# A change to a kernel

A Trainium2 kernel in raw Bass. Each change is traced through the code before it is run; then its result is given, and at the end why.

## The inputs

From the reference program:

~~~python
kernel_name = 'mk_adj_ffn_d2_adj_r2_f294c9'
~~~

The reference program's inputs, by name, type and shape:

~~~text
x: float32 [4096, 128]
adj: int32 [4096, 4096]
L0_gnn_W: float32 [128, 128]
L0_gnn_b: float32 [128]
L0_gnn_a: float32 [128, 1]
L0_ffn_gate_w: float32 [128, 16]
L0_ffn_gate_b: float32 [16]
L0_ffn_w1: float32 [16, 128, 256]
L0_ffn_w2: float32 [16, 128, 256]
L0_ffn_w3: float32 [16, 256, 128]
L1_gnn_W: float32 [128, 128]
L1_gnn_b: float32 [128]
L1_ffn_router_w: float32 [32, 128]
L1_ffn_router_b: float32 [32]
L1_ffn_W1: float32 [32, 128, 32]
L1_ffn_b1: float32 [32, 32]
L1_ffn_W2: float32 [32, 32, 128]
L1_ffn_b2: float32 [32, 128]
~~~

## The kernel

This version passes the check below. Parts that the changes do not touch are left out, as marked.

~~~python
from contextlib import ExitStack
import concourse.bass as bass
from concourse import mybir
ALU = mybir.AluOpType
ACT = mybir.ActivationFunctionType
AX = mybir.AxisListType
F32 = mybir.dt.float32
BF16 = mybir.dt.bfloat16
F16 = mybir.dt.float16
F8 = mybir.dt.float8e4
I32 = mybir.dt.int32
U32 = mybir.dt.uint32
U8 = mybir.dt.uint8
RMAX = bass.bass_isa.ReduceOp.max
ds = bass.ds
P = 128
F8_ONE = 56
EPS = 1e-5
SHIFT = 64.0
# ... lines 20 to 25 stand in the diff
        self.eng, self.sem, self.base, self.n = eng, sem, base, 0
    def then(self, ins):
        ins.then_inc(self.sem, 1)
        self.n += 1
    def wait(self):
        self.eng.wait_ge(self.sem, self.base + self.n)
def over(ap, shape, axis):
    return ap.unsqueeze(axis).to_broadcast(shape)
def build(nc, x, adj_t, g0_w, g0_b, g0_a, gate_w, gate_b, w1, w2, w3, g1_wt, g1_b,
          router_wt, router_b, f_w1, f_b1, f_w2, f_b2, out):
    N, D = x.shape
    NB = N // P
    E0, _, H0 = w1.shape
    E1 = router_wt.shape[1]
    H1 = f_w1.shape[1] // E1
    HC0 = H0 // P
    TOP = 2
    TILES = N * TOP // P + E0
    ROWS = TILES * P
    EH1 = E1 * H1
    KC1 = EH1 // P
# ... lines 47 to 54 stand in the diff
        def ps(name, shape, dt, ctx=whole):
            return ctx.enter_context(nc.psum_tensor(name, shape, dt))
        def sem(name):
            return whole.enter_context(nc.semaphore(name))
        equal_one = sb("equal_one", [P, NB, N], U8)
# ... lines 60 to 73 stand in the diff
            v.then(dve.reciprocal(t, root))
            v.wait()
            v.then(dve.tensor_tensor(t, t, var, ALU.mult))
            v.wait()
            v.then(dve.tensor_tensor(t, t, root, ALU.add))
            v.wait()
            v.then(dve.reciprocal(r, t))
            v.wait()
            v.then(dve.tensor_scalar(r, r, 2.0, None, ALU.mult))
        def row_norms(dve, v, var_ready, root_ready, arrived=None):
            Q = NB // 4
            for q in range(4):
                if arrived:
                    dve.wait_ge(arrived[q], 16)
                with dve.Fori(0, Q) as c:
                    dve.bn_stats(stats[:, ds(c + q * Q, 1), :], xs[:, ds(c + q * Q, 1), :]).then_inc(v.sem, 1)
            v.n += NB
            v.wait()
# ... lines 92 to 94 left out
            v.wait()
            v.then(dve.tensor_scalar(mean[:, :], mean[:, :], 0.5, None, ALU.mult))
            v.then(dve.tensor_tensor(tmp[2][:, :], tmp[2][:, :], tmp[2][:, :], ALU.mult))
            v.wait()
            v.then(dve.scalar_tensor_tensor(out=tmp[3][:, :], in0=tmp[2][:, :], scalar=D / 4.0, in1=tmp[3][:, :],
                                            op0=ALU.mult, op1=ALU.add))
            v.wait()
            dve.tensor_scalar(tmp[0][:, :], tmp[3][:, :], 1.0 / D, EPS, ALU.mult, ALU.add).then_inc(var_ready, 1)
            dve.wait_ge(root_ready, 1)
            inverse_root(dve, v, rstd[:, :], tmp[0][:, :], tmp[1][:, :], tmp[2][:, :])
            v.wait()
        attend_ctx = ExitStack()
        parts = sb("parts", [P, NB, V3], BF16, attend_ctx)
        with ExitStack() as ctx:
            G = 4
# ... lines 110 to 116 stand in the diff
            ha = sb("ha", [P, G, D], F32, ctx)
            values = sb("values", [P, NB, PART], F32, ctx)
            score = sb("score", [P, NB], F32, ctx)
            hsum = sb("hsum", [P, NB], F32, ctx)
            top = sb("top", [P, 2], F32, ctx)
            ps_t = ps("ps_t", [P, 2, G * P], F32, ctx)
            ps_v = ps("ps_v", [P, 2, G * D], F32, ctx)
            x_in = [sem(f"x_in{i}") for i in range(4)]
            w_in, zeroed, cleared = sem("w_in"), sem("zeroed"), sem("cleared")
            ids_ready, ids_zero = sem("ids_ready"), sem("ids_zero")
            v_a, var_ready, root_ready = sem("v_a"), sem("var_ready"), sem("root_ready")
            xn_ready, xt_ready, xt_copied = sem("xn_ready"), sem("xt_ready"), sem("xt_copied")
            val_ready, val_copied, hb_ready, h_ready = sem("val_ready"), sem("val_copied"), sem("hb_ready"), sem("h_ready")
            h_free = sem("h_free")
            local_top, all_top, weight_ready, high_ready, mid_ready = sem("local_top"), sem("all_top"), sem("weight_ready"), sem("high_ready"), sem("mid_ready")
            bias_ready = sem("bias_ready")
            with nc.Block() as block:
                @block.sync
                def _(sp):
                    q = NB // 4
                    for i in range(4):
                        sp.dma_start(xs[:, i * q:(i + 1) * q, :],
                                     x[i * q * P:(i + 1) * q * P, :].rearrange("(c p) d -> p c d", p=P)).then_inc(x_in[i], 16)
# ... lines 140 to 153 stand in the diff
                @block.scalar
                def _(act):
# ... lines 156 to 164 stand in the diff
                        for k in range(2):
                            g = i * 2 + k
                            act.wait_ge(xt_ready, g + 1)
                            act.activation(xnt[:, k, :], ps_t[:, k, :], ACT.Copy).then_inc(xt_copied, 1)
                            act.wait_ge(val_ready, g + 1)
                            act.activation(values[:, ds(g * G, G), 0:D],
                                           ps_v[:, k, :].rearrange("p (c d) -> p c d", c=G), ACT.Copy).then_inc(val_copied, 1)
                            act.wait_ge(hb_ready, g + 1)
                            act.activation(h[:, k, :, :], h[:, k, :, :], ACT.Tanh).then_inc(h_ready, 1)
                    act.wait_ge(bias_ready, 1)
                    act.activation(values[:, :, D], score[:, :], ACT.Exp, bias=top[:, 0:1]).then_inc(weight_ready, 1)
                    act.wait_ge(high_ready, 1)
                    act.activation(parts[:, :, 0:PART], values[:, :, :], ACT.Copy).then_inc(high_ready, 1)
                    act.wait_ge(mid_ready, 1)
                    act.activation(parts[:, :, PART:2 * PART], values[:, :, :], ACT.Copy).then_inc(mid_ready, 1)
                    act.wait_ge(cleared, 16)
# ... lines 181 to 187 stand in the diff
                            pe.wait_ge(xn_ready, g + 1)
                            for c in range(G):
                                t = pe.transpose(ps_t[:, k, c * P:(c + 1) * P], xn[:, k, c, :], ident[:, :])
                            t.then_inc(xt_ready, 1)
                            pe.wait_ge(xt_copied, g + 1)
                            for c in range(G):
                                m = pe.matmul(ps_v[:, k, c * D:(c + 1) * D], xnt[:, k, c * P:(c + 1) * P], w_sb[:, :],
                                              start=True, stop=True)
                            m.then_inc(val_ready, 1)
                @block.vector
# ... lines 198 to 203 stand in the diff
                    STEPS = 1
                    with dve.Fori(0, NB // G // 2) as i:
                        for k in range(2):
# ... lines 207 to 213 left out
                            dve.tensor_tensor(h[:, k, :, :], values[:, ds(g * G, G), 0:D],
                                              over(b_bc[:, :], [P, G, D], 1), ALU.add).then_inc(hb_ready, 1)
                            dve.wait_ge(h_ready, g + 1)
# ... lines 217 to 219 left out
                            dve.wait_ge(v_a, g * STEPS + (base + 1))
                            dve.tensor_reduce(score[:, ds(g * G, G)], ha[:, :, :], AX.X, ALU.add).then_inc(h_free, 1)
# ... lines 222 to 225 left out
                    dve.tensor_scalar(top[:, 0:1], top[:, 1:2], -1.0, SHIFT, ALU.mult, ALU.add).then_inc(bias_ready, 1)
                    dve.wait_ge(weight_ready, 1)
                    v.then(dve.tensor_scalar(hsum[:, :], hsum[:, :], 0.0, None, ALU.not_equal))
                    v.wait()
                    v.then(dve.tensor_tensor(values[:, :, D], values[:, :, D], hsum[:, :], ALU.mult))
                    v.wait()
                    dve.wait_ge(val_copied, NB // G)
                    dve.tensor_tensor(values[:, :, 0:D], values[:, :, 0:D],
                                      values[:, :, D:PART].to_broadcast([P, NB, D]), ALU.mult).then_inc(high_ready, 1)
# ... lines 235 to 238 left out
        with ExitStack() as ctx:
# ... lines 240 to 248 left out
            UN = 6
            NH = 2 * NB
            with nc.Block() as block:
# ... lines 252 to 256 left out
                def _(sp):
                    for j in range(NST):
                        load(sp, j, j % NST, None)
                    with sp.Fori(0, NH // NST - 1) as i:
                        for s in range(NST):
                            load(sp, i * NST + (s + NST), s, i * NST + (s + 1))
                    for j in range(NH // NST * NST, NH):
                        load(sp, j, j % NST, j - NST + 1)
                @block.tensor
                def _(pe):
                    with pe.Fori(0, NB // 2) as i:
                        for k in range(2):
                            b = i * 2 + k
                            pe.wait_ge(mask_ready, b * 2 + 2)
                            pe.wait_ge(agg_free, b + 1)
                            pe.ldweights(ident16[:, :], tile_position=(0, 0))
                            for c in range(NB):
                                m = pe.matmul(ps_a[:, k, 0:V3], mask[k][:, c * P:(c + 1) * P].bitcast(F8), parts[:, c, :],
                                              start=(c == 0), stop=(c == NB - 1))
                            m.then_inc(agg_ready, 1)
                @block.vector
                def _(dve):
# ... lines 279 to 285 left out
                    def finish(b, k, n):
# ... lines 287 to 294 left out
                        row = xs[:, ds(b, 1), :].rearrange("p a d -> p (a d)")
# ... lines 296 to 314 left out
                def _(pool):
                    pool.wait_ge(agg_ready, NB)
                @block.scalar
                def _(act):
                    act.wait_ge(agg_ready, NB)
        attend_ctx.close()
# ... lines 321 to 326 stand in the diff
            gb = sb("gb", [P, E0], F32, ctx)
            falling = sb("falling", [P, E0], F32, ctx)
            tile_edge = sb("tile_edge", [P, NB], F32, ctx)
            tile_no = sb("tile_no", [1, TILES], F32, ctx)
            logit = sb("logit", [P, NB, E0], F32, ctx)
# ... lines 332 to 337 left out
            best = [sb(f"best{k}", [P, NB], F32, ctx) for k in range(TOP)]
            which = sb("which", [P, NB], F32, ctx)
# ... lines 340 to 345 left out
            texp = sb("texp", [1, TILES], F32, ctx)
            ps_t = ps("ps_t2", [P, 2, G * P], F32, ctx)
            ps_l = ps("ps_l", [P, NB * E0], F32, ctx)
            ps_rank = ps("ps_rank", [P, E0 * NB], F32, ctx)
            ps_count = ps("ps_count", [P, E0 * NB], F32, ctx)
# ... lines 351 to 357 stand in the diff
                    sp.dma_start(gw[:, :], gate_w).then_inc(gate_in, 16)
                    sp.dma_start(gb[:, :], gate_b.partition_broadcast(P)).then_inc(gate_in, 16)
                @block.gpsimd
                def _(pool):
                    exact = dict(allow_small_or_imprecise_dtypes=True)
                    pool.iota(falling[:, :], pattern=[[-1, E0]], base=E0, channel_multiplier=0, **exact).then_inc(iotas, 1)
                    pool.iota(tile_edge[:, :], pattern=[[P, NB]], base=0, channel_multiplier=0, **exact).then_inc(iotas, 1)
                    pool.iota(tile_no[:, :], pattern=[[1, TILES]], base=0, channel_multiplier=0, **exact).then_inc(iotas, 1)
                    pool.memset(keep[:, :, :], 1.0).then_inc(iotas, 1)
# ... lines 367 to 378 stand in the diff
                    act.activation(tmp[1][:, :], tmp[0][:, :], ACT.Sqrt).then_inc(root_ready, 1)
                    with act.Fori(0, NB // G // 2) as i:
                        for k in range(2):
                            act.wait_ge(xt_ready, i * 2 + (k + 1))
                            act.activation(xnt[:, k, :], ps_t[:, k, :], ACT.Copy).then_inc(xt_copied, 1)
                    act.wait_ge(gap_ready, 1)
                    act.activation(gates[:, 1, :], tmp[0][:, :], ACT.Exp).then_inc(ratio_ready, 1)
                @block.tensor
                def _(pe):
                    pe.wait_ge(gate_in, 32)
                    for g in range(NB // G):
                        k = g % 2
                        pe.wait_ge(xn_ready, g + 1)
                        for c in range(G):
                            t = pe.transpose(ps_t[:, k, c * P:(c + 1) * P], xn[:, g * G + c, :], ident[:, :])
                        t.then_inc(xt_ready, 1)
                        pe.wait_ge(xt_copied, g + 1)
                        for c in range(G):
                            b = g * G + c
# ... lines 398 to 403 stand in the diff
                    pe.matmul(ps_count[:, :], ones16[:, :], rhs, start=True, stop=True).then_inc(count_ready, 1)
                @block.vector
                def _(dve):
                    v = Steps(dve, v_c)
                    row_norms(dve, v, var_ready, root_ready)
                    with dve.Fori(0, NB // G) as g:
                        for c in range(G):
                            b = g * G + c
                            n = dve.tensor_scalar(xn[:, ds(b, 1), :].rearrange("p a d -> p (a d)"),
                                                  xs[:, ds(b, 1), :].rearrange("p a d -> p (a d)"),
# ... lines 414 to 420 stand in the diff
                                             over(gb[:, :], S3, 1), ALU.add))
                    v.wait()
                    for k in range(TOP):
                        v.then(dve.tensor_reduce(best[k][:, :], logit[:, :, :], AX.X, ALU.max))
                        v.wait()
                        v.then(dve.tensor_tensor(pick[:, :, :], logit[:, :, :], over(best[k][:, :], S3, 2), ALU.is_ge))
                        v.wait()
                        v.then(dve.tensor_tensor(pick[:, :, :], pick[:, :, :], over(falling[:, :], S3, 1), ALU.mult))
                        v.wait()
                        v.then(dve.tensor_reduce(which[:, :], pick[:, :, :], AX.X, ALU.max))
                        v.wait()
                        v.then(dve.tensor_tensor(hot[k][:, :, :], over(falling[:, :], S3, 1), over(which[:, :], S3, 2), ALU.is_equal))
                        v.wait()
                        if k == 0:
                            v.then(dve.scalar_tensor_tensor(out=logit[:, :, :], in0=hot[0][:, :, :], scalar=TOPK_LOW,
                                                            in1=logit[:, :, :], op0=ALU.mult, op1=ALU.add))
                            v.wait()
                    dve.tensor_tensor(both[:, :, :].rearrange("p e b -> p b e"), hot[0][:, :, :], hot[1][:, :, :], ALU.add)\
                       .then_inc(both_ready, 1)
                    dve.tensor_tensor(tmp[0][:, :], best[1][:, :], best[0][:, :], ALU.subtract).then_inc(gap_ready, 1)
                    dve.wait_ge(ratio_ready, 1)
                    v.then(dve.tensor_scalar(tmp[1][:, :], gates[:, 1, :], 1.0, None, ALU.add))
                    v.wait()
                    v.then(dve.reciprocal(gates[:, 0, :], tmp[1][:, :]))
                    v.wait()
                    v.then(dve.tensor_tensor(gates[:, 1, :], gates[:, 1, :], gates[:, 0, :], ALU.mult))
                    dve.wait_ge(count_ready, 1)
                    v.then(dve.tensor_tensor_scan(upto[:, :, :].rearrange("p e b -> p (e b)"), keep[:, :, :].rearrange("p e b -> p (e b)"),
                                                  ps_count[:, :], 0.0, ALU.mult, ALU.add))
                    v.wait()
                    v.then(dve.tensor_tensor(over_edge[:, :, :], upto[:, :, NB - 1:NB].to_broadcast([P, E0, NB]),
                                             over(tile_edge[:, :], [P, E0, NB], 1), ALU.is_gt))
                    v.wait()
# ... lines 454 to 456 left out
                    v.wait()
                    v.then(dve.tensor_tensor_scan(cum[:, :], ones_e[:, :], ntiles[:, :], 0.0, ALU.mult, ALU.add))
                    v.wait()
                    v.then(dve.tensor_tensor(first_row[:, :], cum[:, :], ntiles[:, :], ALU.subtract))
                    v.wait()
# ... lines 462 to 464 left out
                    v.wait()
                    v.then(dve.tensor_tensor(place[:, :, :], place[:, :, :], over(first_row[:, :], [P, E0, NB], 2), ALU.add))
                    v.wait()
                    for k in range(TOP):
                        v.then(dve.tensor_tensor(pick[:, :, :], hot[k][:, :, :], place[:, :, :].rearrange("p e b -> p b e"), ALU.mult))
# ... lines 470 to 476 stand in the diff
                    v.then(dve.tensor_reduce(texp[:, :], past[:, :, :], AX.X, ALU.add))
# ... lines 478 to 507 stand in the diff
                for s in range(UN):
                    step(s, s, s)
                with eng.Fori(1, TILES // UN) as i:
                    for j in range(UN):
# ... lines 512 to 617 stand in the diff
            with nc.Block() as block:
# ... lines 619 to 631 stand in the diff
                    act.activation(tmp[1][:, :], tmp[0][:, :], ACT.Sqrt).then_inc(root_ready, 1)
                    Q = NB // 4
                    for q in range(4):
                        c = slice(q * Q, (q + 1) * Q)
                        act.wait_ge(xn_ready, (q + 1) * Q)
                        act.activation(parts2[:, c, 0:D], xn[:, c, :], ACT.Copy).then_inc(high_ready, 1)
                @block.vector
# ... lines 639 to 649 stand in the diff
                    v.wait()
                    base = v.n
# ... lines 652 to 661 left out
                    for q in range(4):
                        c = slice(q * Q, (q + 1) * Q)
                        dve.wait_ge(high_ready, q + 1)
                        v.then(dve.tensor_tensor(parts2[:, c, D:2 * D], xn[:, c, :], parts2[:, c, 0:D], ALU.subtract))
        with ExitStack() as ctx:
# ... lines 667 to 686 left out
            xn = sb("xn3", [P, 2, 2, D], F16, ctx)
# ... lines 688 to 711 left out
            stored = [sem(f"stored_m{i}") for i in range(2)]
# ... lines 713 to 723 left out
            def runs(known, lag):
                return known is None or 0 <= known - lag < NB
            def has(known, lag, before):
                return known is None or known - lag >= before
            with nc.Block() as block:
                @block.sync
                def _(sp):
                    for n in wide:
                        sp.dma_start(raw[n][:, :], source[n]).then_inc(w_in, 16)
                    sp.dma_start(rb[:, :], router_b.partition_broadcast(P)).then_inc(w_in, 16)
                    sp.dma_start(fb1[:, :], f_b1).then_inc(w_in, 16)
                    def step(u, k, known):
                        if runs(known, 3):
                            sp.wait_ge(fin_ready, u - 2)
                            sp.dma_start(out.rearrange("(b p) d -> b p d", p=P)[ds(u - 3, 1), :, :].rearrange("b p d -> p (b d)"),
                                         fin[:, 1 - k, :]).then_inc(stored[1 - k], 16)
                    in_steps(sp, step)
                    sp.wait_ge(stored[0], NB // 2 * 16)
                    sp.wait_ge(stored[1], NB // 2 * 16)
                @block.gpsimd
                def _(pool):
# ... lines 745 to 751 left out
                    pool.affine_select(out=flat, in_=flat, compare_op=ALU.is_ge, fill=0.0, base=0,
                                       pattern=[[1, EH1]], channel_multiplier=-H1).then_inc(const_ready, 1)
                    pool.wait_ge(const_ready, 3)
                    pool.affine_select(out=flat, in_=flat, compare_op=ALU.is_gt, fill=0.0, base=H1,
                                       pattern=[[-1, EH1]], channel_multiplier=H1).then_inc(const_ready, 1)
# ... lines 757 to 765 left out
                def _(act):
# ... lines 767 to 807 left out
                def _(pe):
                    THREE = ((0, 0), (0, 1), (1, 0))
# ... lines 810 to 885 left out
                def _(dve):
# ... lines 887 to 892 left out
                    def step(u, k, known):
# ... lines 894 to 924 left out
                        if runs(known, 1):
                            row = xs[:, ds(u - 1, 1), :].rearrange("p a d -> p (a d)")
# ... lines 927 to 962 left out
                    def stored_upto(u, k, known):
                        if known is not None:
                            return (known - 3) // 2 * 16
                        return (u - k) * 8 + (k - 3) // 2 * 16
# ... lines 967 to 992 left out
        args.append(nc.dram_tensor(name, v.shape, mybir.dt.from_np(v.dtype), kind="ExternalInput").ap())
# ... lines 994 to 997 left out
~~~

## The check

Each version is built for the chip and then run in the instruction-level simulator with its race detector on. The run must end, and the outputs must be finite and agree with the reference within bounds. A version can fail by a data race, a semaphore race, a deadlock, NaN or inf, wrong values, a read of memory that it has not written, or a refusal by the build. The simulator fills memory that was never written with NaN and refuses most reads of bytes that still belong to an earlier tile.

## Change 1, to the kernel above

~~~diff
--- before.py
+++ after.py
@@ -20,6 +20,7 @@
 S_X = 4096.0
 S_W = 256.0
 S_H = 64.0
+S_E = 16.0
 NEVER = 2.0 ** 100
 class Steps:
     def __init__(self, eng, sem, base=0):
@@ -47,8 +48,11 @@
     V3 = 3 * (D + 1)
     V2 = 2 * D + 1
     PART = D + 1
-    sorted_x = nc.dram_tensor("sorted_x", (ROWS, D), F32).ap()
-    sorted_y = nc.dram_tensor("sorted_y", (ROWS, D), F32).ap()
+    HALF_ROW = D // 2
+    ROW = D + 2
+    NOWHERE = TOP * N
+    sorted_x = nc.dram_tensor("sorted_x", (ROWS, ROW), F32).ap()
+    expert_rows = nc.dram_tensor("expert_rows", (TOP * N, D), F32).ap()
     with ExitStack() as whole:
         def sb(name, shape, dt, ctx=whole):
             return ctx.enter_context(nc.sbuf_tensor(name, shape, dt))
@@ -60,14 +64,13 @@
         xs = sb("xs", [P, NB, D], F32)
         ident = sb("ident", [P, P], F32)
         ident16 = sb("ident16", [P, P], F16)
-        before = sb("before", [P, P], BF16)
-        ones16 = sb("ones16", [P, P], BF16)
         stats = sb("stats", [P, NB, 6], F32)
         mean = sb("mean", [P, NB], F32)
         rstd = sb("rstd", [P, NB], F32)
         tmp = [sb(f"tmp{i}", [P, NB], F32) for i in range(4)]
         pos = sb("pos", [P, TOP, NB], U32)
         gates = sb("gates", [P, TOP, NB], F32)
+        row_ids = sb("row_ids", [P, TOP, NB], U32)
         tile_w12 = sb("tile_w12", [1, TILES], I32)
         tile_w3 = sb("tile_w3", [1, TILES], I32)
         def inverse_root(dve, v, r, var, root, t):
@@ -110,7 +113,7 @@
             w_sb = sb("w_sb", [P, D], F32, ctx)
             b_bc = sb("b_bc", [P, D], F32, ctx)
             a_bc = sb("a_bc", [P, D], F32, ctx)
-            zeros = sb("zeros", [P, D], F32, ctx)
+            zeros = sb("zeros", [P, ROW], F32, ctx)
             xn = sb("xn", [P, 2, G, D], F32, ctx)
             xnt = sb("xnt", [P, 2, G * P], F32, ctx)
             h = sb("h", [P, 2, G, D], F32, ctx)
@@ -140,14 +143,10 @@
                 @block.gpsimd
                 def _(pool):
                     pool.memset(ident[:, :], 0.0).then_inc(ids_zero, 1)
-                    pool.memset(before[:, :], 1.0).then_inc(ids_zero, 1)
-                    pool.memset(ones16[:, :], 1.0).then_inc(ids_zero, 1)
-                    pool.wait_ge(ids_zero, 3)
+                    pool.wait_ge(ids_zero, 1)
                     pool.affine_select(out=ident[:, :], in_=ident[:, :], compare_op=ALU.not_equal, fill=1.0,
                                        base=0, pattern=[[-1, P]], channel_multiplier=1).then_inc(ids_ready, 1)
-                    pool.affine_select(out=before[:, :], in_=before[:, :], compare_op=ALU.is_gt, fill=0.0,
-                                       base=0, pattern=[[1, P]], channel_multiplier=-1).then_inc(ids_ready, 1)
-                    pool.wait_ge(ids_ready, 2)
+                    pool.wait_ge(ids_ready, 1)
                     pool.tensor_copy(ident16[:, :], ident[:, :]).then_inc(ids_ready, 1)
                     pool.wait_ge(local_top, 1)
                     pool.partition_all_reduce(top[:, 1:2], top[:, 0:1], P, RMAX).then_inc(all_top, 1)
@@ -156,9 +155,9 @@
                     act.dma_start(w_sb[:, :], g0_w).then_inc(w_in, 16)
                     act.dma_start(b_bc[:, :], g0_b.partition_broadcast(P)).then_inc(w_in, 16)
                     act.dma_start(a_bc[:, :], g0_a.rearrange("d a -> (a d)").partition_broadcast(P)).then_inc(w_in, 16)
-                    act.wait_ge(zeroed, 1)
+                    act.wait_ge(zeroed, 2)
                     act.dma_start(sorted_x.rearrange("(t p) d -> p t d", p=P),
-                                  over(zeros[:, :], [P, TILES, D], 1)).then_inc(cleared, 16)
+                                  over(zeros[:, :], [P, TILES, ROW], 1)).then_inc(cleared, 16)
                     act.wait_ge(var_ready, 1)
                     act.activation(tmp[1][:, :], tmp[0][:, :], ACT.Sqrt).then_inc(root_ready, 1)
                     with act.Fori(0, NB // G // 2) as i:
@@ -181,7 +180,7 @@
                 @block.tensor
                 def _(pe):
                     pe.wait_ge(w_in, 48)
-                    pe.wait_ge(ids_ready, 3)
+                    pe.wait_ge(ids_ready, 2)
                     with pe.Fori(0, NB // G // 2) as i:
                         for k in range(2):
                             g = i * 2 + k
@@ -198,6 +197,8 @@
                 def _(dve):
                     v = Steps(dve, v_a)
                     dve.memset(zeros[:, :], 0.0).then_inc(zeroed, 1)
+                    dve.wait_ge(zeroed, 1)
+                    dve.memset(zeros[:, D:D + 1].bitcast(U32), NOWHERE).then_inc(zeroed, 1)
                     row_norms(dve, v, var_ready, root_ready, x_in)
                     base = v.n
                     dve.wait_ge(w_in, 48)
@@ -321,6 +322,8 @@
         with ExitStack() as ctx:
             G = 4
             TOPK_LOW = -3e38
+            before = sb("before", [P, P], BF16, ctx)
+            ones16 = sb("ones16", [P, P], BF16, ctx)
             xn = sb("xn_rows", [P, NB, D], F32, ctx)
             xnt = sb("xnt_r", [P, 2, G * P], F32, ctx)
             gw = sb("gw", [P, E0], F32, ctx)
@@ -351,7 +354,7 @@
             v_c, var_ready, root_ready = sem("v_c"), sem("var_ready2"), sem("root_ready2")
             gate_in, xn_ready, xt_ready, xt_copied = sem("gate_in"), sem("xn_ready2"), sem("xt_ready2"), sem("xt_copied2")
             iotas, logit_ready, gap_ready, ratio_ready = sem("iotas"), sem("logit_ready"), sem("gap_ready"), sem("ratio_ready")
-            both_ready, count_ready, pos_ready, scattered = sem("both_ready"), sem("count_ready"), sem("pos_ready"), sem("scattered")
+            both_ready, count_ready = sem("both_ready"), sem("count_ready")
             with nc.Block() as block:
                 @block.sync
                 def _(sp):
@@ -367,12 +370,14 @@
                     pool.memset(ones_e[:, :], 1.0).then_inc(iotas, 1)
                     pool.wait_ge(iotas, 5)
                     pool.memset(keep[:, :, 0:1], 0.0).then_inc(iotas, 1)
-                    pool.wait_ge(pos_ready, 2)
-                    for c in range(NB):
-                        for k in range(TOP):
-                            pool.indirect_dma_start(out=sorted_x, out_offset=bass.IndirectOffsetOnAxis(ap=pos[:, k, c:c + 1], axis=0),
-                                                    in_=xn[:, c, :], in_offset=None).then_inc(scattered, 16)
-                    pool.wait_ge(scattered, 16 * TOP * NB)
+                    pool.memset(before[:, :], 1.0).then_inc(iotas, 1)
+                    pool.memset(ones16[:, :], 1.0).then_inc(iotas, 1)
+                    pool.wait_ge(iotas, 8)
+                    pool.affine_select(out=before[:, :], in_=before[:, :], compare_op=ALU.is_gt, fill=0.0,
+                                       base=0, pattern=[[1, P]], channel_multiplier=-1).then_inc(iotas, 1)
+                    pool.iota(row_ids[:, :, :].rearrange("p k b -> p (k b)"), pattern=[[P, TOP * NB]], base=0,
+                              channel_multiplier=1).then_inc(iotas, 1)
+                    pool.wait_ge(iotas, 10)
                 @block.scalar
                 def _(act):
                     act.wait_ge(var_ready, 1)
@@ -398,6 +403,7 @@
                             m = pe.matmul(ps_l[:, b * E0:(b + 1) * E0], xnt[:, k, c * P:(c + 1) * P], gw[:, :],
                                           start=True, stop=True)
                         m.then_inc(logit_ready, 1)
+                    pe.wait_ge(iotas, 10)
                     pe.wait_ge(both_ready, 1)
                     rhs = both[:, :, :].rearrange("p e b -> p (e b)")
                     pe.matmul(ps_rank[:, :], before[:, :], rhs, start=True, stop=True)
@@ -414,7 +420,7 @@
                                                   mean[:, ds(b, 1)], rstd[:, ds(b, 1)], ALU.subtract, ALU.mult)
                         n.then_inc(xn_ready, 1)
                     S3 = [P, NB, E0]
-                    dve.wait_ge(iotas, 6)
+                    dve.wait_ge(iotas, 10)
                     dve.wait_ge(gate_in, 32)
                     dve.wait_ge(logit_ready, NB // G)
                     v.then(dve.tensor_tensor(logit[:, :, :], ps_l[:, :].rearrange("p (b e) -> p b e", e=E0),
@@ -470,7 +476,7 @@
                         v.wait()
                         v.then(dve.tensor_reduce(best[k][:, :], pick[:, :, :], AX.X, ALU.add))
                         v.wait()
-                        dve.tensor_copy(pos[:, k, :], best[k][:, :]).then_inc(pos_ready, 1)
+                        v.then(dve.tensor_copy(pos[:, k, :], best[k][:, :]))
                     S = [1, TILES, E0]
                     v.then(dve.tensor_tensor(past[:, :, :], over(tile_no[:, :], S, 2), over(cum[0:1, :], S, 1), ALU.is_ge))
                     v.wait()
@@ -478,30 +484,95 @@
                     v.wait()
                     v.then(dve.tensor_scalar(texp[:, :], texp[:, :], float(E0 - 1), None, ALU.min))
                     v.wait()
-                    v.then(dve.tensor_scalar(tile_w12[:, :], texp[:, :], float(2 * H0), None, ALU.mult))
-                    v.then(dve.tensor_scalar(tile_w3[:, :], texp[:, :], float(HC0 * D), None, ALU.mult))
-                    v.wait()
+                    v.then(dve.tensor_scalar(tile_w12[:, :], texp[:, :], float(4 * H0), None, ALU.mult))
+                    v.then(dve.tensor_scalar(tile_w3[:, :], texp[:, :], float(2 * HC0 * D), None, ALU.mult))
+                    v.then(dve.tensor_scalar(rstd[:, :], rstd[:, :], S_X, None, ALU.mult))
+                    v.wait()
+        expert_ctx = ExitStack()
+        w12 = sb("w12", [P, E0, 2, 2 * H0], F16, expert_ctx)
+        w3s = sb("w3s", [P, E0, 2, HC0 * D], F16, expert_ctx)
         with ExitStack() as ctx:
-            UN = 4
-            w12 = sb("w12", [P, E0, 2 * H0], F32, ctx)
-            w3s = sb("w3s", [P, E0, HC0, D], F32, ctx)
-            xt = sb("xt", [P, UN, D], F32, ctx)
-            xT = sb("xT", [P, 2, P], F32, ctx)
-            gate_act = sb("gate_act", [P, 2, H0], F32, ctx)
-            hid = sb("hid", [P, 2, H0], F32, ctx)
-            hT = sb("hT", [P, 2, H0], F32, ctx)
+            R = 4
+            normed = sb("normed", [P, D], F32, ctx)
+            row = sb("row", [P, R, TOP, ROW], F32, ctx)
+            raw12 = sb("raw12", [P, 2, 2 * H0], F32, ctx)
+            raw3 = sb("raw3", [P, 2, HC0 * D], F32, ctx)
+            raw_in = [sem(f"raw_in{i}") for i in range(2)]
+            high_made, low_made = sem("high_made"), sem("low_made")
+            n_ready, pair_ready, rows_ready = sem("n_ready"), sem("pair_ready"), sem("rows_ready")
+            scattered = [sem(f"scattered{i}") for i in range(R)]
+            with nc.Block() as block:
+                @block.sync
+                def _(sp):
+                    for e in range(E0):
+                        if e >= 2:
+                            sp.wait_ge(low_made, 2 * (e - 1))
+                        sp.dma_start(raw12[:, e % 2, 0:H0], w1[e, :, :]).then_inc(raw_in[e % 2], 16)
+                        sp.dma_start(raw12[:, e % 2, H0:2 * H0], w2[e, :, :]).then_inc(raw_in[e % 2], 16)
+                        sp.dma_start(raw3[:, e % 2, :].rearrange("p (c o) -> p c o", c=HC0),
+                                     w3[e, :, :].rearrange("(c p) o -> p c o", p=P)).then_inc(raw_in[e % 2], 16)
+                @block.gpsimd
+                def _(pool):
+                    for c in range(NB):
+                        pool.wait_ge(rows_ready, c + 1)
+                        pool.wait_ge(pair_ready, c * 3 + 3)
+                        for k in range(TOP):
+                            pool.indirect_dma_start(out=sorted_x, out_offset=bass.IndirectOffsetOnAxis(ap=pos[:, k, c:c + 1], axis=0),
+                                                    in_=row[:, c % R, k, :], in_offset=None).then_inc(scattered[c % R], 16)
+                    for r in range(R):
+                        pool.wait_ge(scattered[r], 16 * TOP * NB // R)
+                @block.scalar
+                def _(act):
+                    for c in range(NB):
+                        act.wait_ge(pair_ready, c * 3 + 1)
+                        act.activation(row[:, c % R, 1, 0:D].bitcast(F16), row[:, c % R, 0, 0:D].bitcast(F16), ACT.Copy).then_inc(rows_ready, 1)
+                        if c % 2 == 0:
+                            e = c // 2
+                            act.wait_ge(raw_in[e % 2], 48 * (e // 2 + 1))
+                            act.activation(w12[:, e, 0, :], raw12[:, e % 2, :], ACT.Copy, scale=S_W).then_inc(high_made, 1)
+                            act.activation(w3s[:, e, 0, :], raw3[:, e % 2, :], ACT.Copy, scale=S_W).then_inc(high_made, 1)
+                @block.vector
+                def _(dve):
+                    for c in range(NB):
+                        if c >= 1:
+                            dve.wait_ge(pair_ready, c * 3 - 2)
+                        dve.tensor_scalar(normed[:, :], xs[:, c, :], mean[:, c:c + 1], rstd[:, c:c + 1],
+                                          ALU.subtract, ALU.mult).then_inc(n_ready, 1)
+                        if c >= R:
+                            dve.wait_ge(scattered[c % R], 16 * TOP * (c // R))
+                        dve.tensor_scalar(row[:, c % R, 0, 0:HALF_ROW].bitcast(F16), xs[:, c, :], mean[:, c:c + 1], rstd[:, c:c + 1],
+                                          ALU.subtract, ALU.mult).then_inc(n_ready, 1)
+                        dve.wait_ge(n_ready, c * 2 + 2)
+                        dve.tensor_tensor(row[:, c % R, 0, HALF_ROW:D].bitcast(F16), normed[:, :], row[:, c % R, 0, 0:HALF_ROW].bitcast(F16), ALU.subtract)\
+                           .then_inc(pair_ready, 1)
+                        dve.tensor_copy(row[:, c % R, :, D:D + 1].bitcast(U32), row_ids[:, :, c:c + 1]).then_inc(pair_ready, 1)
+                        dve.tensor_copy(row[:, c % R, :, D + 1:ROW], gates[:, :, c:c + 1]).then_inc(pair_ready, 1)
+                        if c % 2 == 0:
+                            e = c // 2
+                            dve.wait_ge(high_made, 2 * e + 1)
+                            dve.scalar_tensor_tensor(out=w12[:, e, 1, :], in0=raw12[:, e % 2, :], scalar=S_W, in1=w12[:, e, 0, :],
+                                                     op0=ALU.mult, op1=ALU.subtract).then_inc(low_made, 1)
+                            dve.wait_ge(high_made, 2 * e + 2)
+                            dve.scalar_tensor_tensor(out=w3s[:, e, 1, :], in0=raw3[:, e % 2, :], scalar=S_W, in1=w3s[:, e, 0, :],
+                                                     op0=ALU.mult, op1=ALU.subtract).then_inc(low_made, 1)
+        with ExitStack() as ctx:
+            UN = 8
+            HP = 4
+            xt = sb("xt", [P, UN, ROW], F32, ctx)
+            xT = sb("xT", [P, 2, 2, P], F16, ctx)
+            hid = sb("hid", [P, 2, HC0 * P], F32, ctx)
+            hT = sb("hT", [P, HP, 2, HC0 * P], F16, ctx)
             y = sb("y", [P, 2, D], F32, ctx)
-            ps_x = ps("ps_x", [P, 2, 512], F32, ctx)
+            ps_x = ps("ps_x", [P, 2, 2 * 512], F16, ctx)
             ps_h = ps("ps_h", [P, 2, 512], F32, ctx)
-            ps_ht = ps("ps_ht", [P, 2, 512], F32, ctx)
             ps_y = ps("ps_y", [P, 2, 512], F32, ctx)
-            w_in = [sem(f"w_in_e{i}") for i in range(3)]
             row_in = [sem(f"row_in{i}") for i in range(UN)]
             stored = [sem(f"stored{i}") for i in range(2)]
             tx_ready, x_copied, h_ready, gated, hid_ready = sem("tx_ready"), sem("x_copied"), sem("h_ready_e"), sem("gated"), sem("hid_ready")
-            ht_ready, ht_copied, y_ready, y_copied = sem("ht_ready"), sem("ht_copied"), sem("y_ready"), sem("y_copied")
-            w12f = w12[:, :, :].rearrange("p e n -> p (e n)")
-            w3f = w3s[:, :, :, :].rearrange("p e c n -> p (e c n)")
+            high_ready, hp_ready, y_ready, y_scaled = sem("high_ready_e"), sem("hp_ready_e"), sem("y_ready"), sem("y_scaled")
+            w12f = w12[:, :, :, :].rearrange("p e t n -> p (e t n)")
+            w3f = w3s[:, :, :, :].rearrange("p e t n -> p (e t n)")
+            THREE = ((0, 0), (0, 1), (1, 0))
             LAST = TILES + 3
             assert TILES % UN == 0
             def in_steps(eng, step):
@@ -512,106 +583,118 @@
                         step(i * UN + j, j, None)
                 for s in range(TILES, LAST):
                     step(s, s % UN, s)
-            def runs(s, known, lag):
+            def runs(known, lag):
                 return known is None or 0 <= known - lag < TILES
+            def has(known, lag, before):
+                return known is None or known - lag >= before
             with nc.Block() as block:
                 @block.sync
                 def _(sp):
-                    sp.dma_start(w12[:, :, 0:H0], w1.rearrange("e d h -> d e h")).then_inc(w_in[0], 16)
-                    sp.dma_start(w12[:, :, H0:2 * H0], w2.rearrange("e d h -> d e h")).then_inc(w_in[1], 16)
-                    for c in range(HC0):
-                        sp.dma_start(w3s[:, :, c, :], w3[:, c * P:(c + 1) * P, :].rearrange("e p o -> p e o")).then_inc(w_in[2], 16)
                     def load(s, j, known):
-                        if not runs(s, known, 0):
+                        if not runs(known, 0):
                             return
                         if known is None:
-                            sp.wait_ge(tx_ready, s - (UN - 1))
+                            sp.wait_ge(stored[j % 2], (s - j) * 8 - 16 * (UN // 2) + 16 * (j // 2 + 1))
                         sp.dma_start(xt[:, j, :], sorted_x.rearrange("(t p) d -> t p d", p=P)[ds(s, 1), :, :]
                                      .rearrange("t p d -> p (t d)")).then_inc(row_in[j], 16)
                     in_steps(sp, load)
                 @block.gpsimd
                 def _(pool):
-                    pool.wait_ge(y_copied, TILES)
+                    for t in range(TILES):
+                        pool.wait_ge(y_scaled, t + 1)
+                        pool.indirect_dma_start(out=expert_rows, out_offset=bass.IndirectOffsetOnAxis(ap=xt[:, t % UN, D:D + 1].bitcast(U32), axis=0),
+                                                in_=y[:, t % 2, :], in_offset=None, bounds_check=TOP * N - 1, oob_is_err=False).then_inc(stored[t % 2], 16)
+                    pool.wait_ge(stored[0], TILES // 2 * 16)
+                    pool.wait_ge(stored[1], TILES // 2 * 16)
                 @block.scalar
                 def _(act):
                     def step(s, j, known):
-                        if runs(s, known, 0):
+                        if runs(known, 0):
                             k = j % 2
                             act.wait_ge(tx_ready, s + 1)
-                            act.activation(xT[:, k, :], ps_x[:, k, 0:P], ACT.Copy).then_inc(x_copied, 1)
-                        if runs(s, known, 1):
+                            if has(known, 0, 2):
+                                act.wait_ge(h_ready, s - 1)
+                            act.activation(xT[:, k, :, :], ps_x[:, k, 0:2 * P], ACT.Copy).then_inc(x_copied, 1)
+                        if runs(known, 1):
                             k = (j - 1) % 2
                             act.wait_ge(h_ready, s)
-                            act.activation(gate_act[:, k, :], ps_h[:, k, 0:H0], ACT.Silu).then_inc(gated, 1)
-                        if runs(s, known, 3):
-                            k = (j - 3) % 2
-                            act.wait_ge(y_ready, s - 2)
-                            if known is None or known - 3 >= 2:
-                                act.wait_ge(stored[k], stored_upto(s, j, known))
-                            act.activation(y[:, k, :], ps_y[:, k, 0:D], ACT.Copy).then_inc(y_copied, 1)
-                            act.wait_ge(y_copied, s - 2)
-                            act.dma_start(sorted_y.rearrange("(t p) d -> t p d", p=P)[ds(s - 3, 1), :, :]
-                                          .rearrange("t p d -> p (t d)"), y[:, k, :]).then_inc(stored[k], 16)
-                    def stored_upto(s, j, known):
-                        if known is not None:
-                            return (known - 3) // 2 * 16
-                        return (s - j) * 8 + (j - 3) // 2 * 16
+                            if has(known, 1, 2):
+                                act.wait_ge(hp_ready, s - 2)
+                            act.activation(hid[:, k, :], ps_h[:, k, 0:H0], ACT.Silu, scale=1.0 / (S_X * S_W)).then_inc(gated, 1)
+                        if runs(known, 2):
+                            k = (j - 2) % 2
+                            act.wait_ge(hid_ready, s - 1)
+                            if has(known, 2, HP):
+                                act.wait_ge(y_ready, s - (HP + 1))
+                            act.activation(hT[:, (j - 2) % HP, 0, :], hid[:, k, :], ACT.Copy).then_inc(high_ready, 1)
                     in_steps(act, step)
-                    act.wait_ge(stored[0], TILES // 2 * 16)
-                    act.wait_ge(stored[1], TILES // 2 * 16)
                 @block.tensor
                 def _(pe):
                     def row_round(s, j, known):
                         return (known // UN + 1) * 16 if known is not None else (s - j) * (16 // UN) + 16
                     def step(s, j, known):
-                        if runs(s, known, 0):
+                        if runs(known, 0):
                             pe.wait_ge(row_in[j], row_round(s, j, known))
-                            pe.transpose(ps_x[:, j % 2, 0:P], xt[:, j, :], ident[:, :]).then_inc(tx_ready, 1)
-                        if runs(s, known, 1):
+                            if has(known, 0, 2):
+                                pe.wait_ge(x_copied, s - 1)
+                            for a in range(2):
+                                t = pe.transpose(ps_x[:, j % 2, a * P:(a + 1) * P], xt[:, j, a * HALF_ROW:(a + 1) * HALF_ROW].bitcast(F16), ident16[:, :])
+                            t.then_inc(tx_ready, 1)
+                        if runs(known, 1):
                             k = (j - 1) % 2
-                            if known == 1:
-                                for w in w_in:
-                                    pe.wait_ge(w, 16 if w is not w_in[2] else 16 * HC0)
-                            off = pe.value_load(tile_w12[0:1, ds(s - 1, 1)], min_val=0, max_val=(E0 - 1) * 2 * H0)
+                            off = pe.value_load(tile_w12[0:1, ds(s - 1, 1)], min_val=0, max_val=(E0 - 1) * 4 * H0)
                             pe.wait_ge(x_copied, s)
-                            pe.matmul(ps_h[:, k, :], xT[:, k, :], w12f[:, ds(off, 2 * H0)], start=True, stop=True).then_inc(h_ready, 1)
-                        if runs(s, known, 2):
-                            k = (j - 2) % 2
-                            pe.wait_ge(hid_ready, s - 1)
+                            if has(known, 1, 2):
+                                pe.wait_ge(hid_ready, s - 2)
+                            for c in range(2 * HC0):
+                                for a, b in THREE:
+                                    m = pe.matmul(ps_h[:, k, c * P:(c + 1) * P], w12f[:, ds(off + (a * 2 * H0 + c * P), P)], xT[:, k, b, :],
+                                                  start=(a + b == 0), stop=(a == 1))
+                            m.then_inc(h_ready, 1)
+                        if runs(known, 3):
+                            k = (j - 3) % 2
+                            off = pe.value_load(tile_w3[0:1, ds(s - 3, 1)], min_val=0, max_val=(E0 - 1) * 2 * HC0 * D)
+                            pe.wait_ge(hp_ready, s - 2)
+                            if has(known, 3, 2):
+                                pe.wait_ge(y_scaled, s - 4)
                             for c in range(HC0):
-                                t = pe.transpose(ps_ht[:, k, c * P:(c + 1) * P], hid[:, k, c * P:(c + 1) * P], ident[:, :])
-                            t.then_inc(ht_ready, 1)
-                        if runs(s, known, 3):
-                            k = (j - 3) % 2
-                            off = pe.value_load(tile_w3[0:1, ds(s - 3, 1)], min_val=0, max_val=(E0 - 1) * HC0 * D)
-                            pe.wait_ge(ht_copied, s - 2)
-                            if known is None or known - 3 >= 2:
-                                pe.wait_ge(y_copied, s - 4)
-                            for c in range(HC0):
-                                m = pe.matmul(ps_y[:, k, 0:D], hT[:, k, c * P:(c + 1) * P], w3f[:, ds(off + c * D, D)],
-                                              start=(c == 0), stop=(c == HC0 - 1))
+                                for a, b in THREE:
+                                    m = pe.matmul(ps_y[:, k, 0:D], hT[:, (j - 3) % HP, a, c * P:(c + 1) * P],
+                                                  w3f[:, ds(off + (b * HC0 * D + c * D), D)],
+                                                  start=(c + a + b == 0), stop=(c + a == HC0))
                             m.then_inc(y_ready, 1)
                     in_steps(pe, step)
                 @block.vector
                 def _(dve):
                     def step(s, j, known):
-                        if runs(s, known, 1):
+                        if runs(known, 1):
                             k = (j - 1) % 2
                             dve.wait_ge(gated, s)
-                            dve.tensor_tensor(hid[:, k, :], gate_act[:, k, :], ps_h[:, k, H0:2 * H0], ALU.mult).then_inc(hid_ready, 1)
-                        if runs(s, known, 2):
-                            k = (j - 2) % 2
-                            dve.wait_ge(ht_ready, s - 1)
-                            if known is None or known - 2 >= 2:
-                                dve.wait_ge(y_ready, s - 3)
-                            dve.tensor_copy(hT[:, k, :], ps_ht[:, k, 0:H0]).then_inc(ht_copied, 1)
+                            dve.scalar_tensor_tensor(out=hid[:, k, :], in0=ps_h[:, k, H0:2 * H0], scalar=S_E / (S_X * S_W),
+                                                     in1=hid[:, k, :], op0=ALU.mult, op1=ALU.mult).then_inc(hid_ready, 1)
+                        if runs(known, 2):
+                            dve.wait_ge(high_ready, s - 1)
+                            dve.tensor_tensor(hT[:, (j - 2) % HP, 1, :], hid[:, (j - 2) % 2, :], hT[:, (j - 2) % HP, 0, :], ALU.subtract)\
+                               .then_inc(hp_ready, 1)
+                        if runs(known, 3):
+                            k = (j - 3) % 2
+                            dve.wait_ge(y_ready, s - 2)
+                            if has(known, 3, 2):
+                                dve.wait_ge(stored[k], stored_upto(s, j, known))
+                            dve.tensor_scalar(y[:, k, :], ps_y[:, k, 0:D], xt[:, (j - 3) % UN, D + 1:ROW],
+                                              1.0 / (S_W * S_E), ALU.mult, ALU.mult).then_inc(y_scaled, 1)
+                    def stored_upto(s, j, known):
+                        if known is not None:
+                            return (known - 3) // 2 * 16
+                        return (s - j) * 8 + (j - 3) // 2 * 16
                     in_steps(dve, step)
+        expert_ctx.close()
         mean_ctx = ExitStack()
         parts2 = sb("parts2", [P, NB, V2], F16, mean_ctx)
         with ExitStack() as ctx:
             rows = sb("rows", [P, TOP, NB, D], F32, ctx)
             v_d, var_ready, root_ready = sem("v_d"), sem("var_ready3"), sem("root_ready3")
-            gathered = [sem(f"gathered{i}") for i in range(NB)]
+            gathered = [sem(f"gathered{i}") for i in range(8)]
             xn_ready, high_ready, bias_in = sem("xn_ready3"), sem("high_ready3"), sem("bias_in")
             wb = sb("wb", [P, D], F32, ctx)
             xn = rows[:, 0, :, :]
@@ -619,13 +702,12 @@
                 @block.sync
                 def _(sp):
                     sp.dma_start(wb[:, :], g1_b.partition_broadcast(P)).then_inc(bias_in, 16)
-                @block.gpsimd
-                def _(pool):
-                    for c in range(NB):
+                    for q in range(len(gathered)):
+                        c = NB // len(gathered)
                         for k in range(TOP):
-                            pool.indirect_dma_start(out=rows[:, k, c, :], out_offset=None, in_=sorted_y,
-                                                    in_offset=bass.IndirectOffsetOnAxis(ap=pos[:, k, c:c + 1], axis=0))\
-                                .then_inc(gathered[c], 16)
+                            lo = k * N + q * c * P
+                            sp.dma_start(rows[:, k, q * c:(q + 1) * c, :],
+                                         expert_rows[lo:lo + c * P, :].rearrange("(c p) d -> p c d", p=P)).then_inc(gathered[q], 16)
                 @block.scalar
                 def _(act):
                     act.wait_ge(var_ready, 1)
@@ -639,11 +721,11 @@
                 def _(dve):
                     v = Steps(dve, v_d)
                     v.then(dve.memset(parts2[:, :, 2 * D:V2], 1.0))
-                    for c in range(NB):
-                        dve.wait_ge(gathered[c], 16 * TOP)
+                    for q in range(len(gathered)):
+                        c = slice(q * NB // len(gathered), (q + 1) * NB // len(gathered))
+                        dve.wait_ge(gathered[q], 16 * TOP)
                         for k in range(TOP):
-                            v.then(dve.scalar_tensor_tensor(out=xs[:, c, :], in0=rows[:, k, c, :], scalar=gates[:, k, c:c + 1],
-                                                            in1=xs[:, c, :], op0=ALU.mult, op1=ALU.add))
+                            v.then(dve.tensor_tensor(xs[:, c, :], xs[:, c, :], rows[:, k, c, :], ALU.add))
                             v.wait()
                     row_norms(dve, v, var_ready, root_ready)
                     v.then(dve.tensor_scalar(rstd[:, :], rstd[:, :], S_X, None, ALU.mult))
~~~

### Trace

1. Hunks in order.
- Constants: `S_E`, `HALF_ROW`, `ROW = D + 2` and `NOWHERE = TOP * N`. `sorted_x` is widened to `ROW`, and `sorted_y` gives way to `expert_rows`.
- Whole-kernel buffers: `before` and `ones16` leave, `row_ids` enters.
- First block: `zeros` is widened, with a second memset. `ids_zero`, `ids_ready` and `zeroed` counts change.
- Routing block: `before`, `ones16` and `row_ids` are made under `iotas`, up to 10. The scatter leaves, tile offsets double, and `rstd` is scaled.
- New block: weights split into fp16 pairs, rows packed in four slots and scattered.
- Expert block: fp16 pairs, UN=8, transposed hidden, scatter from `y`.
- Mean block: plain loads replace the gather, and `gathered` has 8 semaphores.

2. Sizes. The old full-bank matmul into `ps_h[:, k, :]` with `2 * H0` columns gives H0=256, HC0=2. The transposes fit D=128. The new weight loop needs E0 = NB/2. Largest fitting candidate: NB=32, N=4096, E0=16, TILES=80 (`ps_l` then has 512 columns, one bank).

3. Does that candidate fit? Whole-kernel bytes per partition: `equal_one` 131072, `xs` 16384, `ident` 512, `ident16` 256, `stats` 768, `mean` and `rstd` 256, `tmp` 512, `pos`, `gates` and `row_ids` 768, tile tables 640. That is 151168. Weights: `w12` 16·2·512·2=32768, `w3s` 16384, giving 200320. Expert block: `xt` 4160, `xT` 1024, `hid` 2048, `hT` 4096, `y` 1024 = 12352. Total 212672, against 208 KiB = 212992. It fits, by 320 bytes at most. The Trainium skill's SBUF page gives 208 KiB only as approximate, so a small risk stays. The packing block needs 512+4160+4096+2048=10816, less. PSUM takes 2+2+2 banks.

4. First block. The identity is made after `ids_zero` 1, copied after `ids_ready` 1, and PE waits for 2: one affine_select, one copy, correct. The second memset waits for `zeroed` 1 and the clearing DMA for 2. The cleared row is zeros with 8192 in column D as uint32. The memset of an integer into a uint32 view is taken to store 8192; 8192 is exact in fp32.

5. Routing counts. falling, tile_edge, tile_no, keep, ones_e make 5; keep's zeros 6; before 7; ones16 8; affine_select 9; row_ids 10. Pool waits for 8 before reading `before`, while PE and DVE wait for 10. `row_ids[p,k,b]` = p + 128(k·NB+b) = k·N + b·P + p. Could scaling `rstd` overtake its readers? Those fed `xn_ready`, then PE, then `logit_ready`, which DVE waited for. The `pos` copies are counted through `v`, and a later `v.wait()` covers them.

6. Packing block, c=0: `normed`, then high into slot 0, `n_ready` 2, low, `pair_ready` 1, ids 2, gates 3. ACT waits for 1 and copies pair 0 to pair 1; Pool waits for `rows_ready` 1 and `pair_ready` 3. c=1: `normed` is rewritten after `pair_ready` 1, its reader. c=4: `scattered[0]` ≥ 32, both DMAs of c=0. c=31: slot 3, 32·7=224, seven earlier pairs. Can DVE overwrite what ACT reads? Pool scattered only after `rows_ready`, so the scattered wait covers ACT too.

7. Weights there: e=0 ACT waits for 48, three DMAs. DVE low waits for `high_made` 1 and 2, which carry the `raw_in` wait. SP e=2 waits for `low_made` 2, both lows of e=0, after ACT's reads. e=15: ACT waits for 48·8 on parity 1, the eighth round. Each engine waits only on earlier work of the others, so there is no cycle.

8. Widths: `row[..., 0:HALF_ROW].bitcast(F16)` is 128 halves, matching `xs[:, c, :]`. LayerNorm with D=128 bounds |x| near 11.3, times 4096 about 46000, inside fp16. Id and gate copies are [P,2,1] on both sides, and the ids copy below 8192, exact.

9. Expert loads. s=8, j=0: `stored[0]` ≥ 64−64+16=16, tile 0 scattered. s=15, j=7: 64−64+64=64 on parity 1, tile 7 the fourth odd one. s=79, j=7: 72·8−64+64=576, tile 71 the 36th odd. The scatter follows the transpose and the gate read, so slot `xt[j]` is free. `row_round`: s=8 gives 32.

10. Are two DMAs in flight on one `stored` semaphore? The page on DMA warns that such counts mix. DVE writes `y[k]` for tile t only after `stored[k]` ≥ 16·(t//2): s=8, j=0, tile 5, 64−32=32. So tile t's scatter is issued only after t−2's has landed.

11. PE and ACT, step s. Transpose of tile s waits for `x_copied` s−1 (tile s−2). ACT copies after `tx_ready` s+1 and `h_ready` s−1, so PE has read the old xT. PE's hidden of tile s−1 waits for `x_copied` s and `hid_ready` s−2 (tile s−3), freeing bank k. Silu waits for `h_ready` s and `hp_ready` s−2, which frees `hid[k]`. DVE multiplies after `gated`, so ACT and DVE do not meet in one bank.

12. `hT` slot: ACT for tile s−2 waits for `y_ready` s−5, tile s−6, the same slot mod 4. DVE's low follows `high_ready` s−1. PE's y for tile s−3 waits for `hp_ready` s−2 and `y_scaled` s−4 (tile s−5). At s=3 the skipped waits are right, and the drain s=80..82 runs only lags 1 to 3. Longest chain: PE s lag 1 needs ACT s−1, ACT s lag 1 needs PE s, DVE s needs ACT s; acyclic.

13. Accumulation. For c=0..3 each region does (0,0) start, (0,1), (1,0) stop. The PSUM page says a start clears bits over the whole bank, not data; the groups run one after another, so finished regions keep their sums. `ps_y` starts at c=a=b=0 and stops at c=1, a=1: 1+1==HC0. Nothing in that bank starts in between.

14. Operands. Transposes are fp16 to fp16 PSUM with `ident16`, unit step, even count. `ps_h` chunk = w chunkᵀ·xT, hidden on partitions, which is what the y matmul takes as stationary. Offsets: e·4·H0 + a·2·H0 + c·P matches `(e t n)`; e·2·HC0·D + b·HC0·D + c·D likewise. Scales: `S_E/(S_X·S_W)`, then `1/(S_W·S_E)` times gate, cancel. The copy `xT[:, k, :, :]` from `ps_x[:, k, 0:2 * P]` pairs [P,2,128] with [P,256]: equal element counts and order, but shapes differ. The Trainium skill does not say whether a builder compares them, so this remains open.

15. Padding rows: index 8192 > `bounds_check` 8191, dropped. Every (k, token) has one row, so all of `expert_rows` is written. Pool waits both `stored` totals, 40·16 each, before the block ends.

16. Mean block: `lo = k*N + q*c*P` with (c p) order matches the ids. Each `gathered[q]` gets 32 from two loads and DVE waits for 32. Gates are already in `y`, so a plain add is right. `xn` aliases `rows[:, 0]` only after counted reads. Semaphores: +11 +4, −2 −3, and `gathered` 32 to 8, net lower.

17. Weighing: no fault is established. The riskiest new access is the reload of `xt[j]` under a scatter reading its id column, closed by `sp.wait_ge(stored[j % 2], ...)`. What is left is build-side: the shape pair of step 14 and the margin of step 3, 320 bytes at most. The forecast is a pass.

Verdict before the run: it passes the check (chance of passing: 77 in 100).

### Result

The version passed the check.

## Why change 1 passed

A near version failed with a data race:

~~~text
RaceCondition: Single-core race (core 0)
WRITE(expert_rows) without proper synchronization with prior op WRITE(expert_rows) that updates stored0 to 576, but this WRITE only waited on stored0 >= 560. Both are SDMA packets (numbered per (queue, engine) ring, over the whole run, in the order their producers registered them): prior is packets on SWDGE queue 0 (qPoolDynamic) engines 8,9,10,11,12,13,14,15 (#134 on engine 0); current is packets on SWDGE queue 0 (qPoolDynamic) engines 8,9,10,11,12,13,14,15 (#135 on engine 0): the two DMAs spray these bytes over their engines differently (or the simulator does not know which engine moves whic [cut]
[cut]
~~~

From that version to this one:

~~~diff
--- before.py
+++ after.py
@@ -51,6 +51,7 @@
     HALF_ROW = D // 2
     ROW = D + 2
+    NOWHERE = TOP * N
     sorted_x = nc.dram_tensor("sorted_x", (ROWS, ROW), F32).ap()
-    expert_rows = nc.dram_tensor("expert_rows", (1 + TOP * N, D), F32).ap()
+    expert_rows = nc.dram_tensor("expert_rows", (TOP * N, D), F32).ap()
     with ExitStack() as whole:
         def sb(name, shape, dt, ctx=whole):
@@ -155,5 +156,5 @@
                     act.dma_start(b_bc[:, :], g0_b.partition_broadcast(P)).then_inc(w_in, 16)
                     act.dma_start(a_bc[:, :], g0_a.rearrange("d a -> (a d)").partition_broadcast(P)).then_inc(w_in, 16)
-                    act.wait_ge(zeroed, 1)
+                    act.wait_ge(zeroed, 2)
                     act.dma_start(sorted_x.rearrange("(t p) d -> p t d", p=P),
                                   over(zeros[:, :], [P, TILES, ROW], 1)).then_inc(cleared, 16)
@@ -197,4 +198,6 @@
                     v = Steps(dve, v_a)
                     dve.memset(zeros[:, :], 0.0).then_inc(zeroed, 1)
+                    dve.wait_ge(zeroed, 1)
+                    dve.memset(zeros[:, D:D + 1].bitcast(U32), NOWHERE).then_inc(zeroed, 1)
                     row_norms(dve, v, var_ready, root_ready, x_in)
                     base = v.n
@@ -373,5 +376,5 @@
                     pool.affine_select(out=before[:, :], in_=before[:, :], compare_op=ALU.is_gt, fill=0.0,
                                        base=0, pattern=[[1, P]], channel_multiplier=-1).then_inc(iotas, 1)
-                    pool.iota(row_ids[:, :, :].rearrange("p k b -> p (k b)"), pattern=[[P, TOP * NB]], base=1,
+                    pool.iota(row_ids[:, :, :].rearrange("p k b -> p (k b)"), pattern=[[P, TOP * NB]], base=0,
                               channel_multiplier=1).then_inc(iotas, 1)
                     pool.wait_ge(iotas, 10)
@@ -601,5 +604,5 @@
                         pool.wait_ge(y_scaled, t + 1)
                         pool.indirect_dma_start(out=expert_rows, out_offset=bass.IndirectOffsetOnAxis(ap=xt[:, t % UN, D:D + 1].bitcast(U32), axis=0),
-                                                in_=y[:, t % 2, :], in_offset=None).then_inc(stored[t % 2], 16)
+                                                in_=y[:, t % 2, :], in_offset=None, bounds_check=TOP * N - 1, oob_is_err=False).then_inc(stored[t % 2], 16)
                     pool.wait_ge(stored[0], TILES // 2 * 16)
                     pool.wait_ge(stored[1], TILES // 2 * 16)
@@ -703,5 +706,5 @@
                         c = NB // len(gathered)
                         for k in range(TOP):
-                            lo = 1 + k * N + q * c * P
+                            lo = k * N + q * c * P
                             sp.dma_start(rows[:, k, q * c:(q + 1) * c, :],
                                          expert_rows[lo:lo + c * P, :].rearrange("(c p) d -> p c d", p=P)).then_inc(gathered[q], 16)
~~~

The new row scatter is the easiest place to break. `sorted_x` has 80·128 = 10240 rows for 8192 assignments, so 2048 rows are padding and keep the id they were cleared to. In the near version `zeros` gave them id 0, real ids began at 1 (`base=1`), and `expert_rows` had a spare row 0. Every padding row therefore wrote row 0.

Scatters of neighbouring tiles are not ordered. Before writing `y` for tile t, DVE waits only until t−2 on the same `stored[k]` has landed. The message fits likely tiles 70 and 71. Tile 70 brings `stored0` to 36·16 = 576. Tile 71's scatter inherits only the wait made before tile 70's `y`, 35·16 = 560. That two DMAs need a completion wait even on one queue comes from the skill's DMA page; the two unordered writes and the counts 576 and 560 come from the message, and the tile numbers are worked out from those counts.

Here `dve.memset(zeros[:, D:D + 1].bitcast(U32), NOWHERE)`, with `act.wait_ge(zeroed, 2)`, gives padding id 8192. `bounds_check=TOP * N - 1, oob_is_err=False` drops ids above 8191. Real ids k·N + b·P + p are distinct, so the still unordered scatters touch disjoint rows. `base=0` and `lo = k * N + q * c * P` shift writer and reader together.

On a chip. No chip run of this version is shown, and a pass in the simulator leaves that open.

The trace in hindsight. The forecast was right. Step 15 decided it: 8192 exceeds 8191 and is dropped, and each (k, token) has one row. It used this for coverage only. Step 10 ordered t against t−2 but never tested t against t−1, where the near version raced, and step 17 ranked the `xt[j]` reload above it. The pass settles for the simulator the build doubts of steps 3 and 14 (320 spare bytes at most, [P,2,128] against [P,256]). It does not settle step 4's assumed integer memset: the bits of the float 8192.0, read as uint32, also exceed 8191 and would be dropped as well. The message's 576 needs at least 71 tiles, which supports the inferred 80.

To carry over. When padding rows go through an indirect scatter, check which destination they share and whether neighbouring scatters are ordered; if they are not, order them with a wait, or give the rows that they write distinct indices, for example with padding dropped by the bounds check.
